# A change to a kernel

A Trainium2 kernel in raw Bass. Each change is traced through the code before it is run; then its result is given, and at the end why.

## The inputs

From the reference program:

~~~python
kernel_name = 'mk_xattn_ffn_d2_seqx_r4_552c55'
~~~

The reference program's inputs, by name, type and shape:

~~~text
x: float32 [4, 512, 256]
ctx_1024: float32 [4, 1601, 256]
mask_BxSxS2_bk1: bool [4, 512, 1601]
L0_xattn_W_kv: float32 [256, 512]
L0_xattn_b_kv: float32 [512]
L0_xattn_W_q: float32 [256, 256]
L0_xattn_b_q: float32 [256]
L0_xattn_W1: float32 [256, 1024]
L0_xattn_b1: float32 [1024]
L0_xattn_W2: float32 [1024, 256]
L0_xattn_b2: float32 [256]
L0_ffn_norm_w: float32 [256]
L0_ffn_gate_w: float32 [8, 256]
L0_ffn_gate_b: float32 [8]
L0_ffn_mlp1_w: float32 [8, 512, 256]
L0_ffn_mlp1_b: float32 [8, 512]
L0_ffn_mlp2_w: float32 [8, 256, 256]
L0_ffn_mlp2_b: float32 [8, 256]
L1_xattn_Wq: float32 [256, 1024]
L1_xattn_Wk: float32 [256, 1024]
L1_xattn_Wv: float32 [256, 1024]
L1_xattn_Wo: float32 [1024, 256]
L1_xattn_bo: float32 [256]
L1_ffn_router_w: float32 [256, 64]
L1_ffn_router_b: float32 [64]
L1_ffn_w1: float32 [64, 256, 64]
L1_ffn_b1: float32 [64, 64]
L1_ffn_w2: float32 [64, 64, 256]
L1_ffn_b2: float32 [64, 256]
L1_ffn_sw1: float32 [2, 256, 512]
L1_ffn_sb1: float32 [2, 512]
L1_ffn_sw2: float32 [2, 512, 256]
L1_ffn_sb2: float32 [2, 256]
~~~

## The kernel

This version passes the check below. Parts that the changes do not touch are left out, as marked.

~~~python
from contextlib import ExitStack
import concourse.bass as bass
from concourse import mybir
F32 = mybir.dt.float32
BF16 = mybir.dt.bfloat16
F32R = mybir.dt.float32r
U8 = mybir.dt.uint8
I32 = mybir.dt.int32
U32 = mybir.dt.uint32
ACT = mybir.ActivationFunctionType
ALU = mybir.AluOpType
AX = mybir.AxisListType
P = 128
B, S, D = 4, 512, 256
S2 = 1601
KD = D // P
QT = S // P
NT = B * QT
S2P = S2 + 1
KT = -(-S2 // P)
# ... lines 21 to 45 left out
def _place(table, parts):
    at = 0
# ... lines 48 to 58 left out
def build_program(nc, x, ctxT, ctx, mask, cols, rows, l0_wqT, l0_wkT, l0_wv, l0_w1, l0_w2, gate_wT,
                  mlp1, mlp2, mlp1_bT, mlp2_b, l1_wp, router_w, l1_w1, l1_w2, l1_b2, out):
    with ExitStack() as ctx_all:
        def sem(name):
            return ctx_all.enter_context(nc.semaphore(name))
        def keep(name, shape, dt=F32):
            return ctx_all.enter_context(nc.sbuf_tensor(name, shape, dt))
        def arena():
            stack = ExitStack()
            def sb(name, shape, dt=F32):
                return stack.enter_context(nc.sbuf_tensor(name, shape, dt))
            return stack, sb
        X = keep("X", [P, NT, D])
        ident = keep("ident", [P, P])
        halfneg = keep("halfneg", [P, NT])
        C = keep("C", [P, NCOLS])
        R = keep("R", [P, NROWS])
        stT, sb = arena()
        ZT = sb("ZT", [P, B, 2, KD, S], F32R)
# ... lines 78 to 83 left out
        Z = keep("Z", [P, QT, D])
# ... lines 85 to 96 left out
        PS = ctx_all.enter_context(nc.psum_tensor("PS", [P, 8, 512], F32))
# ... lines 98 to 138 left out
        a_cT = sb("a_cT", [P, KD, S2])
# ... lines 140 to 143 left out
        a_c = [sb(f"a_c{h}", [P, KD, S2P], F32R) for h in range(2)]
        a_raw_nat = sb("a_raw_nat", [P, KT, D])
        a_nat = [sb(f"a_nat{h}", [P, KT, D], F32R) for h in range(2)]
        a_w = [sb(f"a_w{h}", [P, 2, KD, D], F32R) for h in range(2)]
        a_qb = sb("a_qb", [P, KD])
        a_p = sb("a_p", [P, S2])
        a_pt = [sb(f"a_pt{h}", [P, KT, P], F32R) for h in range(2)]
        a_un = sb("a_un", [P, 2, D])
        a_cs = sb("a_cs", [P, NT])
        fl_m = sb("fl_m", [P, QT, S2], U8)
        a_mx = sb("a_mx", [P, QT])
        a_nm = sb("a_nm", [P, QT])
        a_nb = sb("a_nb", [P, QT])
# ... lines 157 to 159 left out
        with ExitStack() as first_use:
            a_raw = first_use.enter_context(nc.sbuf_tensor("a_raw", [P, 3, KD, D], F32))
# ... lines 162 to 262 left out
        g_cr = sb("g_cr", [P, KD, S2])
        g_c = [sb(f"g_c{h}", [P, KD, S2P], F32R) for h in range(2)]
        g_mu = sb("g_mu", [P, QT, S2], U8)
        memG = attn_memory("g_", S2, [(P * j, min(P, S2 - P * j)) for j in range(KT)], 1)
# ... lines 267 to 271 left out
        LN = {k: sem("ln_" + k) for k in ("moments", "ve", "rstd", "z", "turned", "hi", "lo", "shift", "h",
# ... lines 273 to 276 left out
        def wait_past(eng, s, value):
            if isinstance(value, int) and value <= 0:
                return
            eng.wait_ge(s, value)
# ... lines 281 to 290 left out
        def ln_moments(dve, s, batches):
            L = LN
            first, done = s * NT + batches[0] * QT, s * NT + batches[-1] * QT + QT
            cols_of = slice(batches[0] * QT, batches[-1] * QT + QT)
            for b in batches:
                for n in range(b * QT, b * QT + QT):
                    dve.bn_stats(st[:, n, :], X[:, n, :]).then_inc(L["moments"], 1)
            dve.wait_ge(L["moments"], first + done)
            for b in batches:
                for n in range(b * QT, b * QT + QT):
                    dve.bn_aggr(mv[:, n, :], st[:, n, :]).then_inc(L["moments"], 1)
            dve.wait_ge(L["moments"], 2 * done)
            dve.tensor_scalar(ve[:, cols_of], mv[:, cols_of, 1], LN_EPS, None, ALU.add).then_inc(L["ve"], len(batches))
        def ln_rstd(pool, s, batches):
            cols_of = slice(batches[0] * QT, batches[-1] * QT + QT)
# ... lines 306 to 308 left out
        def ln_stats(dve, s, b):
            for n in range(b * QT, b * QT + QT):
                dve.bn_stats(st[:, n, :], X[:, n, :]).then_inc(LN["moments"], 1)
        def ln_aggregate(dve, s, b):
            dve.wait_ge(LN["moments"], 2 * (s * NT + b * QT) + QT)
            for n in range(b * QT, b * QT + QT):
                dve.bn_aggr(mv[:, n, :], st[:, n, :]).then_inc(LN["moments"], 1)
            dve.wait_ge(LN["moments"], 2 * (s * NT + b * QT) + 2 * QT)
        def ln_variance(dve, s, b):
            cols_of = slice(b * QT, b * QT + QT)
            dve.tensor_scalar(ve[:, cols_of], mv[:, cols_of, 1], LN_EPS, None, ALU.add).then_inc(LN["ve"], 1)
        def ln_scale(dve, s, b, tiles=range(QT)):
            dve.wait_ge(LN["rstd"], s * B + b + 1)
            wait_past(dve, LN["turned"], (s * B + b) * 2)
            for i in tiles:
                n = b * QT + i
                dve.tensor_scalar(Z[:, i, :], X[:, n, :], mv[:, n, 0:1], rs[:, n:n + 1], ALU.subtract, ALU.mult
                                  ).then_inc(LN["z"], 1)
        def ln_turn(pe, s, b, j, bank, rms=False, freed=2):
# ... lines 328 to 330 left out
            src, at = (e_H, b * QT + 2 * j) if rms else (Z, 2 * j)
            for i in range(2):
                for k in range(KD):
                    last = pe.transpose(PS[:, bank, k * D + i * P:k * D + (i + 1) * P],
                                        src[:, at + i, k * P:(k + 1) * P], ident[:, :])
# ... lines 336 to 338 left out
        def ln_places(s, b, j, bank):
            at = slice(j * 2 * P, (j + 1) * 2 * P)
            return [ZT[:, turned_place(s, b), h, :, at] for h in range(2)], PS[:, bank, :].rearrange("p (k t) -> p k t", k=KD)
        def ln_high(act, s, b, j, bank):
            parts, ps = ln_places(s, b, j, bank)
            act.wait_ge(LN["turned"], (s * B + b) * 2 + j + 1)
            act.activation(parts[0], ps, ACT.Copy).then_inc(LN["hi"], 1)
        def ln_low(dve, s, b, j, bank):
            parts, ps = ln_places(s, b, j, bank)
            dve.wait_ge(LN["hi"], (s * B + b) * 2 + j + 1)
            dve.tensor_tensor(parts[1], ps, parts[0].bitcast(F32), ALU.subtract).then_inc(LN["lo"], 1)
        def ln_dve(dve, s, after=None, batches=range(B)):
            ln_moments(dve, s, batches)
            for b in batches:
                ln_scale(dve, s, b)
# ... lines 354 to 357 left out
        def ln_pe(pe, s, after=None, batches=range(B)):
# ... lines 359 to 363 left out
        def ln_act(act, s, after=None, batches=range(B)):
            for b in batches:
                for j in range(2):
                    ln_high(act, s, b, j, 6 + j)
                if after:
                    after(b)
        def wait_blocks(eng, s):
            eng.wait_ge(LN["lo"], 2 * B * (s + 1))
        A = {k: sem("a_" + k) for k in (
            "w_in", "wv_in", "wp", "nat_hi", "nat_lo", "w_hi", "w_lo", "pad", "ctxT_in", "nat_in", "ctx_hi", "ctx_lo",
            "qp", "qp_hi", "qp_lo", "csum", "s", "own", "nb", "exp", "norm", "t", "t_out_act", "t_out_dve", "u", "ut",
            "u_hi", "u_lo", "o", "o_hi", "o_lo")}
        TG = [(0, 4), (4, 4), (8, 4), (12, 1)]
# ... lines 377 to 384 stand in the diff
            def load_x(b):
                sp.dma_start(X[:, b * QT:(b + 1) * QT, :], x[b].rearrange("(i p) d -> p i d", p=P)).then_inc(x_in[b], 16)
            def load_turned(b):
                wait_past(sp, A["ctx_lo"], b * KD)
                sp.dma_start(a_cT[:, :, :], ctxT[b].rearrange("(k p) s -> p k s", p=P)).then_inc(A["ctxT_in"], 16)
            def load_plain(b):
                wait_past(sp, A["nat_lo"], b * len(TG))
                sp.dma_start(a_raw_nat[:, 0:KT - 1, :],
                             ctx[b, 0:(KT - 1) * P].rearrange("(t p) d -> p t d", p=P)).then_inc(A["nat_in"], 16)
                sp.dma_start(a_raw_nat[0:KLAST, KT - 1, :], ctx[b, (KT - 1) * P:S2]).then_inc(A["nat_in"], 16)
# ... lines 395 to 398 left out
            for j, w in enumerate((l0_wqT, l0_wkT)):
                sp.dma_start(a_raw[:, j, :, :], w.rearrange("(k p) n -> p k n", p=P)).then_inc(A["w_in"], 16)
# ... lines 401 to 405 left out
            sp.dma_start(a_raw[:, 2, :, :], l0_wv.rearrange("(k p) n -> p k n", p=P)).then_inc(A["wv_in"], 16)
# ... lines 407 to 411 left out
            sp.wait_ge(A["pad"], 3)
# ... lines 413 to 424 left out
        def a_pe(pe):
            def fold_weights():
                pe.wait_ge(A["w_in"], 32)
                for m in range(KD):
                    for k in range(KD):
                        last = pe.matmul(PS[:, 4, m * D:(m + 1) * D], a_raw[:, 0, k, m * P:(m + 1) * P], a_raw[:, 1, k, :],
                                         start=k == 0, stop=k == KD - 1)
                last.then_inc(A["wp"], 1)
            def fold_biases():
                pe.wait_ge(const_in, 16)
                for m in range(KD):
                    for k in range(KD):
                        last = pe.matmul(PS[:, 5, m:m + 1], a_raw[:, 1, k, m * P:(m + 1) * P], col("bq", k),
                                         start=k == 0, stop=k == KD - 1)
                last.then_inc(A["wp"], 1)
                pe.wait_ge(A["pad"], 4)
                for k in range(KD):
                    pe.matmul(PS[:, 2, 0:D], a_bk[:, k, :], a_raw[:, 0, k, :], start=k == 0, stop=k == KD - 1)
# ... lines 443 to 445 left out
            def project(b):
                pe.wait_ge(LN["lo"], b * 2 + 2)
                pe.wait_ge(A["w_lo"], 1)
                for m in range(KD):
                    for k in range(KD):
                        last = split_matmul(pe, PS[:, q_banks(b)[m], :], [w[:, 0, k, m * P:(m + 1) * P] for w in a_w],
                                            [ZT[:, turned_place(0, b), h, k, :] for h in range(2)], k == 0, k == KD - 1)
                    last.then_inc(A["qp"], 1)
            def attend(n):
                pe.wait_ge(A["t_out_dve"], (n + 1) * len(TG))
                wait_past(pe, A["norm"], n - 1)
                for g, (t0, nt) in enumerate(TG):
                    pe.wait_ge(A["nat_lo"], n // QT * len(TG) + g + 1)
                    for t in range(t0, t0 + nt):
                        w = P if t < KT - 1 else KLAST
                        last = split_matmul(pe, PS[:, 6, n % 2 * D:(n % 2 + 1) * D], [p[0:w, t, :] for p in a_pt],
                                            [c[0:w, t, :] for c in a_nat], t == 0, t == KT - 1)
                last.then_inc(A["u"], 1)
            def turn_attended(n):
                pe.wait_ge(A["norm"], n + 1)
                wait_past(pe, A["u_lo"], n)
                for k in range(KD):
                    last = pe.transpose(PS[:, 7, k * P:(k + 1) * P], a_un[:, n % 2, k * P:(k + 1) * P], ident[:, :])
                last.then_inc(A["ut"], 1)
            def output(b):
                pe.wait_ge(A["u_lo"], b * QT + QT)
                pe.wait_ge(A["w_lo"], 4)
                pe.wait_ge(A["t_out_dve"], (b + 1) * QT * len(TG))
                for m in range(KD):
                    for k in range(KD):
# ... lines 476 to 486 stand in the diff
                            pe.wait_ge(LN["lo"], (b + 1) * 2 + 2)
                        if i == 3:
                            pe.wait_ge(A["qp_lo"], (b + 2) * KD)
                    at = slice(CW * c, CW * c + CW + 2)
                    for k in range(KD):
                        last = split_matmul(pe, PS[:, c, 0:CW + 2], [ZT[:, b, h, k, i * P:(i + 1) * P] for h in range(2)],
                                            [a[:, k, at] for a in a_c], k == 0, k == KD - 1)
                last.then_inc(A["s"], 1)
            fold_weights()
            for j in range(2):
                ln_turn(pe, 0, 0, j, 6 + j)
            fold_biases()
# ... lines 499 to 508 stand in the diff
                    attend(n - 1)
                pe.wait_ge(A["exp"], 2 * n + 1)
                if i == 1 and b:
                    pe.wait_ge(A["o_lo"], b * KD)
                for g, (t0, nt) in enumerate(TG):
                    if g == 3:
                        pe.wait_ge(A["exp"], 2 * n + 2)
# ... lines 516 to 522 stand in the diff
                if b + 1 < B:
                    if i == 1:
                        for j in range(2):
                            ln_turn(pe, 0, b + 1, j, 2 + j)
                    if i == 2:
                        project(b + 1)
            m_hidden(pe, 0)
            attend(NT - 1)
            m_hidden(pe, 1)
            turn_attended(NT - 1)
            output(B - 1)
        def a_act(act):
            def product():
                act.wait_ge(A["wp"], 1)
                act.activation(a_w[0][:, 0, :, :], PS[:, 4, :].rearrange("p (k d) -> p k d", k=KD), ACT.Copy
                               ).then_inc(A["w_hi"], 1)
            def queries_back(b):
                if turned_place(0, b) == b:
                    act.wait_ge(A["qp"], (b + 1) * KD)
                act.wait_ge(A["w_lo"], 2)
                for m in range(KD):
                    act.wait_ge(A["qp"], b * KD + m + 1)
                    act.activation(ZT[:, b, 0, m, :], PS[:, q_banks(b)[m], :], ACT.Identity, bias=a_qb[:, m:m + 1]
                                   ).then_inc(A["qp_hi"], 1)
            def context(b, k):
                act.wait_ge(A["ctxT_in"], b * 16 + 16)
                act.activation(a_c[0][:, k, 0:S2], a_cT[:, k, :], ACT.Copy).then_inc(A["ctx_hi"], 1)
            def attended(n):
                act.wait_ge(A["ut"], n + 1)
                act.wait_ge(A["t_out_dve"], min(n + 2, NT) * len(TG))
                act.activation(a_u[0][:, :, n % QT * P:(n % QT + 1) * P],
                               PS[:, 7, 0:KD * P].rearrange("p (k t) -> p k t", k=KD), ACT.Copy).then_inc(A["u_hi"], 1)
            def output(b):
                for m in range(KD):
                    act.wait_ge(A["o"], b * KD + m + 1)
                    act.activation(ZT[:, b, 0, m, :], PS[:, 4 + m, :], ACT.Identity,
                                   bias=col("bv", m)).then_inc(A["o_hi"], 1)
            def plain_high(b):
                act.wait_ge(A["nat_in"], b * 32 + 32)
                wait_past(act, A["u"], b * QT)
                for t0, nt in TG:
                    w = P if t0 + nt < KT else KLAST
                    act.activation(a_nat[0][0:w, t0:t0 + nt, :], a_raw_nat[0:w, t0:t0 + nt, :], ACT.Copy
                                   ).then_inc(A["nat_hi"], 1)
            def flags(n):
                b, i = n // QT, n % QT
                act.wait_ge(flag_in, b * 16 + 16)
                for at, into in ((slice(0, W0), fl_a), (slice(W0, S2), fl_b)):
                    act.activation(fl_m[:, i, at], fl_m[:, i, at], ACT.Copy, accum_out=into[:, n:n + 1]
# ... lines 572 to 576 left out
                context(0, k)
            queries_back(0)
            plain_high(0)
            act.wait_ge(A["wv_in"], 32)
            act.activation(a_w[0][:, 1, :, :], a_raw[:, 2, :, :], ACT.Copy).then_inc(A["w_hi"], 1)
            for n in range(NT):
                b, i = n // QT, n % QT
                if i == QT - 1 and b + 1 < B:
                    act.wait_ge(A["s"], n + 1)
                    for k in range(KD):
                        context(b + 1, k)
# ... lines 588 to 596 stand in the diff
                wait_past(act, A["u"], n)
                for g, (t0, nt) in enumerate(TG):
                    w = P if t0 + nt < KT else KLAST
# ... lines 600 to 606 stand in the diff
                    if i == 1:
                        for j in range(2):
                            ln_high(act, 0, b + 1, j, 2 + j)
                    if i == 2:
                        queries_back(b + 1)
                if i == 0 and b:
                    plain_high(b)
                if n in DENSE_AT:
                    dense_high(act, DENSE_AT.index(n))
                flags(n)
            m_gelu(act, 0)
# ... lines 618 to 620 left out
        def a_pool(pool):
            ln_rstd(pool, 0, [0])
            pool.memset(a_c[0][:, :, S2:S2P].bitcast(F32), 0.0).then_inc(A["pad"], 1)
            pool.memset(a_c[1][:, :, S2:S2P].bitcast(F32), 0.0).then_inc(A["pad"], 1)
            pool.memset(e_zero[:, :], 0.0).then_inc(A["pad"], 1)
            pool.wait_ge(const_in, 16)
            pool.tensor_copy(a_bk[:, :, :], C[:, COLS["bk"][0]:COLS["bk"][0] + KD].unsqueeze(2).to_broadcast([P, KD, P])
                             ).then_inc(A["pad"], 1)
# ... lines 629 to 632 left out
        def a_dve(dve):
            def product():
                dve.wait_ge(A["w_hi"], 1)
                dve.tensor_tensor(a_w[1][:, 0, :, :], PS[:, 4, :].rearrange("p (k d) -> p k d", k=KD),
                                  a_w[0][:, 0, :, :].bitcast(F32), ALU.subtract).then_inc(A["w_lo"], 1)
            def queries_back(b):
                for m in range(KD):
                    dve.wait_ge(A["qp_hi"], b * KD + m + 1)
                    dve.scalar_tensor_tensor(ZT[:, b, 1, m, :], PS[:, q_banks(b)[m], :], a_qb[:, m:m + 1],
                                             ZT[:, b, 0, m, :].bitcast(F32), ALU.add, ALU.subtract).then_inc(A["qp_lo"], 1)
            def shift(b):
                dve.wait_ge(LN["z"], (b + 1) * QT)
                for i in range(QT):
                    n = b * QT + i
                    wait_past(dve, A["csum"], b * (QT + 1) + i)
                    dve.tensor_tensor_reduce(a_sc[:, :], Z[:, i, :], a_vb[:, 0:D], 1.0, 0.0, ALU.mult, ALU.add,
                                             a_cs[:, n:n + 1]).then_inc(A["csum"], 1)
                dve.wait_ge(A["csum"], b * (QT + 1) + QT)
                at = a_cs[:, b * QT:(b + 1) * QT]
                dve.tensor_scalar(at, at, a_vb[:, D:D + 1], None, ALU.add).then_inc(A["csum"], 1)
            def context(b, k):
                dve.wait_ge(A["ctx_hi"], b * KD + k + 1)
                dve.tensor_tensor(a_c[1][:, k, 0:S2], a_cT[:, k, :], a_c[0][:, k, 0:S2].bitcast(F32),
                                  ALU.subtract).then_inc(A["ctx_lo"], 1)
# ... lines 657 to 662 left out
            def attended(n):
                at = slice(n % QT * P, (n % QT + 1) * P)
                dve.wait_ge(A["u_hi"], n + 1)
                dve.tensor_tensor(a_u[1][:, :, at], PS[:, 7, 0:KD * P].rearrange("p (k t) -> p k t", k=KD),
                                  a_u[0][:, :, at].bitcast(F32), ALU.subtract).then_inc(A["u_lo"], 1)
            def output(b):
                for m in range(KD):
                    dve.wait_ge(A["o_hi"], b * KD + m + 1)
                    dve.scalar_tensor_tensor(ZT[:, b, 1, m, :], PS[:, 4 + m, :], col("bv", m),
                                             ZT[:, b, 0, m, :].bitcast(F32), ALU.add, ALU.subtract).then_inc(A["o_lo"], 1)
            def moments(b):
                dve.wait_ge(x_in[b], 16)
                ln_moments(dve, 0, [b])
            def plain_low(b, g):
                t0, nt = TG[g]
                w = P if t0 + nt < KT else KLAST
                dve.wait_ge(A["nat_hi"], b * len(TG) + g + 1)
                dve.tensor_tensor(a_nat[1][0:w, t0:t0 + nt, :], a_raw_nat[0:w, t0:t0 + nt, :],
                                  a_nat[0][0:w, t0:t0 + nt, :].bitcast(F32), ALU.subtract).then_inc(A["nat_lo"], 1)
            moments(0)
            ln_scale(dve, 0, 0)
            product()
            dve.wait_ge(A["wp"], 2)
            dve.tensor_copy(a_qb[:, :], PS[:, 5, 0:KD]).then_inc(A["w_lo"], 1)
            for j in range(2):
                ln_low(dve, 0, 0, j, 6 + j)
            dve.wait_ge(A["pad"], 2)
            for k in range(KD):
                context(0, k)
            dve.wait_ge(A["wp"], 3)
            dve.tensor_copy(a_vb[:, :], PS[:, 2, 0:D + 1]).then_inc(A["w_lo"], 1)
            queries_back(0)
            dve.wait_ge(A["w_lo"], 3)
            shift(0)
            plain_low(0, 0)
            plain_low(0, 1)
# ... lines 699 to 705 stand in the diff
                dve.tensor_scalar(a_nm[:, i:i + 1], a_mx[:, i:i + 1], cs, -1.0, ALU.add,
                                  ALU.mult).then_inc(A["own"], 1)
                dve.wait_ge(A["own"], 4 * n + 2)
                dve.tensor_tensor(a_nb[:, i:i + 1], a_nm[:, i:i + 1], cs, ALU.add).then_inc(A["nb"], 1)
# ... lines 710 to 715 stand in the diff
                if i == QT - 1 and b + 1 < B:
                    for k in range(KD):
                        context(b + 1, k)
                if i == 1 and b:
                    output(b - 1)
                dve.wait_ge(A["exp"], 2 * n + 2)
                dve.tensor_tensor(a_lt[:, i:i + 1], a_l[:, i:i + 1], a_p[:, 4 * CW:S2], ALU.add
                                  ).then_inc(A["own"], 1)
                dve.wait_ge(A["own"], 4 * n + 3)
# ... lines 725 to 735 stand in the diff
                if b + 1 < B:
                    if i == 1:
                        for j in range(2):
# ... lines 739 to 752 stand in the diff
                if n in DENSE_AT:
                    dense_low(dve, DENSE_AT.index(n))
                if n in B2_AT:
                    dve.wait_ge(A["wv_in"], 32)
                    for bb in range(2 * B2_AT.index(n), 2 * B2_AT.index(n) + 2):
                        dve.wait_ge(LN["z"], (bb + 1) * QT)
                        dve.tensor_tensor(X[:, bb * QT:(bb + 1) * QT, :], X[:, bb * QT:(bb + 1) * QT, :],
                                          row("b2").unsqueeze(1).to_broadcast([P, QT, D]), ALU.add).then_inc(bias_added, 1)
                if b + 2 < B:
                    if i == 1:
                        moments(b + 2)
                    if i == 2:
                        dve.wait_ge(A["csum"], (b + 2) * (QT + 1))
                        ln_scale(dve, 0, b + 2)
                        shift(b + 2)
# ... lines 768 to 772 left out
        def mask_flag_dve(dve):
            dve.wait_ge(flag_red, 2 * NT)
            dve.tensor_reduce(fl_s[:, 0:1], fl_a[:, :], AX.X, ALU.min).then_inc(flag_sum, 1)
            dve.tensor_reduce(fl_s[:, 1:2], fl_b[:, :], AX.X, ALU.max).then_inc(flag_sum, 1)
# ... lines 777 to 780 left out
            dve.tensor_tensor(fl_a[:, 0:1], fl_s[:, 1:2], fl_s[:, 0:1], ALU.subtract).then_inc(flag_sum, 1)
# ... lines 782 to 784 left out
        def ffn_sems(tag, *own):
            return {k: sem(tag + "_" + k) for k in ("w_in", "w1_hi", "w2_hi", "w_lo", "h", "h_hi", "h_lo", "y", *own)}
        SPLIT_AT = 1
        def split_act(act, F, mem):
            def split(g, wpar):
                act.wait_ge(F["w_in"], g * 32 + 32)
                wait_past(act, F["y"], (g - 1) * B)
                act.activation(mem["w1"][wpar][0][:, :, :], mem["w1r"][:, :, :], ACT.Copy).then_inc(F["w1_hi"], 1)
# ... lines 793 to 799 left out
        def split_dve(dve, F, mem):
            def split(g, wpar):
                dve.wait_ge(F["w1_hi"], g + 1)
                dve.tensor_tensor(mem["w1"][wpar][1][:, :, :], mem["w1r"][:, :, :],
                                  mem["w1"][wpar][0][:, :, :].bitcast(F32), ALU.subtract).then_inc(F["w_lo"], 1)
                dve.wait_ge(F["w2_hi"], g + 1)
                dve.tensor_tensor(mem["w2"][wpar][1][:, :, :], mem["w2r"][:, :, :],
                                  mem["w2"][wpar][0][:, :, :].bitcast(F32), ALU.subtract).then_inc(F["w_lo"], 1)
            return split
        def dense_high(act, g):
            act.wait_ge(M["w_in"], g * 32 + 32)
            if g:
                act.wait_ge(A["ctx_lo"], B * KD)
                act.wait_ge(A["csum"], B * (QT + 1))
                for i in range(GR):
                    act.wait_ge(SP_[f"z_in{i}"], 16)
            act.activation(memM["w1"][g][0][:, :, :], memM["w1r"][:, :, :], ACT.Copy).then_inc(M["w1_hi"], 1)
            act.activation(memM["w2"][g][0][:, :, :], memM["w2r"][:, :, :], ACT.Copy).then_inc(M["w2_hi"], 1)
        def dense_low(dve, g):
            dve.wait_ge(M["w1_hi"], g + 1)
            dve.tensor_tensor(memM["w1"][g][1][:, :, :], memM["w1r"][:, :, :], memM["w1"][g][0][:, :, :].bitcast(F32),
                              ALU.subtract).then_inc(M["w_lo"], 1)
            dve.wait_ge(M["w2_hi"], g + 1)
            dve.tensor_tensor(memM["w2"][g][1][:, :, :], memM["w2r"][:, :, :], memM["w2"][g][0][:, :, :].bitcast(F32),
                              ALU.subtract).then_inc(M["w_lo"], 1)
# ... lines 825 to 827 left out
        def high_hidden(eng, F, mem, u, b, m, KTH, ready, source_unit=None):
            eng.wait_ge(ready, (u if source_unit is None else source_unit) * KTH + m + 1)
            wait_past(eng, F["y"], u - 1)
            if eng is nc.scalar:
                i = eng.activation(mem["h"][b % 2][0][:, m, :], mem["hf"][:, m, :], ACT.Copy)
# ... lines 833 to 835 left out
        def low_hidden(eng, F, mem, u, b, m, KTH):
            eng.wait_ge(F["h_hi"], u * KTH + m + 1)
            eng.tensor_tensor(mem["h"][b % 2][1][:, m, :], mem["hf"][:, m, :],
                              mem["h"][b % 2][0][:, m, :].bitcast(F32), ALU.subtract).then_inc(F["h_lo"], 1)
# ... lines 840 to 842 left out
        BR = {k: sem("br_" + k) for k in ("w_in", "w_hi", "w_lo", "lt", "lt_out", "lg", "own", "sig", "wt",
# ... lines 844 to 862 left out
        def attn_sems(tag):
            return {k: sem("c" + tag + k) for k in (
                "w_in", "w_hi", "w_lo", "q", "q_hi", "q_lo", "k", "k_hi", "k_lo", "v", "v_out", "s", "min", "exp", "rl",
                "norm", "t", "t_out_act", "t_out_dve", "u", "u_hi", "u_lo", "y", "x", "ctx_in", "ctx_hi", "ctx_lo",
                "mask_in", "mask", "pad", "qk_in", "wo_in", "wv_in")}
# ... lines 868 to 871 left out
        def early_in(n):
            return [(k, which, i) for k, (which, i, at) in enumerate(EARLY) if at == n]
        def early_load(sp, k):
# ... lines 875 to 882 left out
            if which == "ctx":
                sp.dma_start(c_cr[:, :, :], ctxT[i, :, W0:S2].rearrange("(k p) s -> p k s", p=P)).then_inc(PF["ctx_in"], 16)
# ... lines 885 to 896 left out
        def early_high(act, k, which, i):
# ... lines 898 to 903 left out
            act.activation(into[0], raw, ACT.Copy).then_inc(PF["hi"], 1)
        def early_low(pool, k, which, i):
            raw, into = early_places(which, i)
            pool.wait_ge(PF["hi"], k + 1)
            pool.tensor_tensor(into[1], raw, into[0].bitcast(F32), ALU.subtract).then_inc(PF["lo"], 1)
        def early_mask(sp, b):
            sp.dma_start(c_mu[b % 2][:, :, :], mask[b, :, W0:S2].rearrange("(i p) s -> p i s", p=P)
                         ).then_inc(PF["mask_in"], 16)
        def m_sync(sp, g):
            wait_past(sp, M["w_lo"], g * 2)
# ... lines 914 to 966 left out
        def m_hidden(pe, v, tick=None):
            b, g = v // 2, v % 2
            pe.wait_ge(M["w_lo"], g * 2 + 2)
            pe.wait_ge(A["o_lo"], (b + 1) * KD)
            for m in range(4):
# ... lines 972 to 975 left out
                for k in range(KD):
                    last = split_matmul(pe, PS[:, m, :], [w[:, k, m * P:(m + 1) * P] for w in memM["w1"][g]],
                                        [ZT[:, b, h, k, :] for h in range(2)], k == 0, k == KD - 1)
# ... lines 979 to 981 left out
        def m_gelu(act, v, ms=range(4)):
            for m in ms:
                act.wait_ge(M["h"], v * 4 + m + 1)
                wait_past(act, M["h_lo"], (v - 1) * 4 + m + 1)
                act.activation(memM["hf"][:, m, :], PS[:, m, :], ACT.Gelu, bias=col("b1", v % 2 * 4 + m)
# ... lines 987 to 1003 left out
        def gather(pool, b):
# ... lines 1005 to 1008 left out
            for k in range(2):
                for i in range(QT):
                    at = e_at[:, b // 2, k, b % 2 * QT + i:b % 2 * QT + i + 1]
                    pool.indirect_dma_start(rows_of[:, k, i, :], None, ys[b // 2][:, :],
                                            bass.IndirectOffsetOnAxis(ap=at, axis=0)).then_inc(SP_[f"moved{b % 2}"], 16)
# ... lines 1014 to 1017 left out
        def mb_pe(pe):
# ... lines 1019 to 1037 left out
            def logits(b):
                pe.wait_ge(LN["lo"], (B + b) * 2 + 2)
                pe.wait_ge(BR["w_lo"], 1)
# ... lines 1041 to 1070 left out
            def m_tick(t):
# ... lines 1072 to 1074 left out
                for b in range(2):
                    at = t - 16 * b
# ... lines 1077 to 1179 left out
        def mb_act(act):
            def logits_out(b):
                act.wait_ge(BR["lt"], b + 1)
                wait_past(act, BR["lg"], b)
                act.activation(b_lt[:, :], PS[0:E0, 7, :], ACT.Identity,
                               bias=col("gate_b", 0)[0:E0]).then_inc(BR["lt_out"], 1)
# ... lines 1186 to 1189 left out
            def z_add(b, tiles=range(QT)):
                act.wait_ge(LN["shift"], b + 1)
# ... lines 1192 to 1221 left out
            def out_of(q):
                act.wait_ge(SP_["y"], q + 1)
                wait_past(act, SP_[f"stored{q % NY}"], 16 * (q // NY))
                act.activation(e_y[q % NY][:, :], PS[:, 4 + q % 2, 0:D], ACT.Copy).then_inc(SP_["y_out"], 1)
# ... lines 1226 to 1254 left out
            act.activation(b_gate[0][:, :, :], b_gate_raw[:, :, :], ACT.Copy).then_inc(BR["w_hi"], 1)
# ... lines 1256 to 1295 left out
        def tables(pool):
            pool.wait_ge(M["w_lo"], 4)
# ... lines 1298 to 1348 left out
        def mb_dve(dve):
# ... lines 1350 to 1360 left out
            def moments(b):
                at = slice(b * QT, (b + 1) * QT)
                ln_stats(dve, 1, b)
                ln_aggregate(dve, 1, b)
                dve.tensor_scalar(ve2[:, 0, :], mv[:, at, 1], LN_EPS, None, ALU.add)
                dve.tensor_scalar(ve2[:, 1, :], mv[:, at, 1], 1.0 + RMS_EPS, LN_EPS * RMS_EPS, ALU.mult, ALU.add
                                  ).then_inc(LN["ve"], 1)
# ... lines 1368 to 1373 left out
            def normalised_twice(b):
# ... lines 1375 to 1380 left out
                dve.scalar_tensor_tensor(e_ac[:, b, 1, :], mv[:, b * QT:(b + 1) * QT, 0], -1.0, rs2[:, 0, :], ALU.mult, ALU.mult
                                         ).then_inc(LN["shift"], 1)
# ... lines 1383 to 1385 left out
            def two_greatest(b):
# ... lines 1387 to 1395 left out
                dve.tensor_tensor(b_d[:, bt], b_top[:, :, 0], b_top[:, :, 1], ALU.subtract).then_inc(BR["own"], 1)
# ... lines 1397 to 1401 left out
                dve.tensor_copy(b_if[:, :, :], b_ix[:, :, 0:2]).then_inc(BR["own"], 1)
# ... lines 1403 to 1419 left out
            def block_counts(g):
# ... lines 1421 to 1426 left out
                dve.tensor_reduce(e_nb[:, :], e_cmp[:, :], AX.X, ALU.add).then_inc(SP_["planned"], 1)
# ... lines 1428 to 1430 left out
            def slots(g):
# ... lines 1432 to 1438 left out
                dve.tensor_reduce(e_pf[:, :, :], e_sel[:, :, :, :], AX.X, ALU.add).then_inc(SP_["planned"], 1)
                dve.wait_ge(SP_["planned"], s + 3)
                dve.tensor_copy(e_at[:, g, :, :], e_pf[:, :, :]).then_inc(SP_["planned"], 1)
            def owners(g):
# ... lines 1443 to 1449 left out
                dve.scalar_tensor_tensor(e_hot[:, g, :], e_n[0:E0, 0:NB], e_cs[:, 0:1], e_ge[:, :], ALU.is_ge,
                                         ALU.subtract).then_inc(SP_["planned"], 1)
# ... lines 1452 to 1457 left out
                dve.tensor_scalar(e_wk[:, bt, :], e_wr[:, bt, :], 1.0 / ALPHA, None, ALU.mult).then_inc(BR["own"], 1)
# ... lines 1459 to 1533 left out
            dve.wait_ge(BR["w_hi"], 1)
            dve.tensor_tensor(b_gate[1][:, :, :], b_gate_raw[:, :, :], b_gate[0][:, :, :].bitcast(F32),
                              ALU.subtract).then_inc(BR["w_lo"], 1)
# ... lines 1537 to 1580 left out
        DM = ffn_sems("d", "act", "mul", "wb_in0", "wb_in1")
        attn_done = sem("attn_done")
        DR = {k: BR[k] for k in ("w_in", "w_hi", "w_lo", "lt", "lt_out", "lg", "wt", "wt_out")}
        DR |= {k: sem("dr_" + k) for k in ("one", "max", "exp", "own", "sel", "w", "stored0", "stored1")}
# ... lines 1585 to 1593 left out
        def d_first_low(dve, layer):
            dve.wait_ge(DM[f"w{layer}_hi"], 1)
            dve.tensor_tensor(memD[f"w{layer}"][0][1][:, :, :], memD[f"w{layer}r"][:, :, :],
                              memD[f"w{layer}"][0][0][:, :, :].bitcast(F32), ALU.subtract).then_inc(DM["w_lo"], 1)
        def d_hidden(pe, u, ms=range(4)):
            g, b = u // B, u % B
            if b == 0:
                pe.wait_ge(DM["w_lo"], g * 2 + 1 if u == 0 else g * 2 + 2)
# ... lines 1602 to 1609 left out
        def d_silu(act, u, ms=range(4)):
            b1 = COLS["l1_b1"][0] + u // B * 4
            for m in ms:
                act.wait_ge(DM["h"], u * 4 + m + 1)
                wait_past(act, DM["h_lo"], (u - 1) * 4 + m + 1)
                act.activation(memD["hf"][:, m, :], PS[:, m, :], ACT.Silu,
                               bias=C[:, b1 + m:b1 + m + 1]).then_inc(DM["act"], 1)
        def d_sync(sp):
            sp.dma_start(d_rw_raw[:, :, :], router_w.rearrange("(k p) e -> p k e", p=P)).then_inc(DR["w_in"], 16)
            sp.dma_start(d_b2[:, :], l1_b2).then_inc(DR["w_in"], 16)
            def weights(g):
                sp.wait_ge(DM["w_lo"], g * 2)
# ... lines 1622 to 1645 left out
        def d_pe(pe):
            def second(u):
                g, b = u // B, u % B
                pe.wait_ge(DM["h_lo"], u * 4 + 4)
                if u == 0:
                    pe.wait_ge(DM["w_lo"], 2)
# ... lines 1652 to 1665 left out
            def logits(b):
                if b == 0:
                    pe.wait_ge(LN["lo"], 2 * B * 4)
                    pe.wait_ge(DR["w_lo"], 2)
# ... lines 1670 to 1676 left out
            def turn_logits(b):
                pe.wait_ge(DR["lt_out"], B + b + 1)
                wait_past(pe, DR["exp"], b * QT)
# ... lines 1680 to 1703 left out
        def d_act(act):
            split = split_act(act, DM, memD)
            def logits_out(b):
# ... lines 1707 to 1709 left out
                act.activation(d_lt[b % 2][:, :], PS[0:E1, 6, :], ACT.Identity,
                               bias=col("router_b", 0)[0:E1]).then_inc(DR["lt_out"], 1)
            def exponentials(b):
                act.wait_ge(DR["max"], b + 1)
                for i in range(QT):
                    n = b * QT + i
                    act.activation(d_pr[:, n, :], d_turned(b)[:, i * E1:(i + 1) * E1], ACT.Exp,
                                   bias=d_nm[:, n:n + 1], accum_out=d_sm[:, n:n + 1]).then_inc(DR["exp"], 1)
            def weights_out(b):
                act.wait_ge(DR["wt"], b + 1)
                act.activation(d_wT[b][0:E1, :], PS[0:E1, 6, :], ACT.Copy).then_inc(DR["wt_out"], 1)
            for u in range(DU):
                g, b = u // B, u % B
                d_silu(act, u, range(2, 4) if u == 0 else range(4))
                if u == 0:
                    act.wait_ge(DR["w_in"], 64)
                    act.activation(d_rw[0][:, :, :], d_rw_raw[:, :, :], ACT.Copy).then_inc(DR["w_hi"], 1)
# ... lines 1727 to 1751 left out
        def d_dve(dve):
            split = split_dve(dve, DM, memD)
            def greatest(b):
                dve.wait_ge(DR["lg"], B + b + 1)
                dve.tensor_reduce(d_nm[:, b * QT:(b + 1) * QT], d_turned(b).rearrange("p (i e) -> p i e", e=E1),
                                  AX.X, ALU.max, negate=True).then_inc(DR["max"], 1)
            def weights(b):
                ts = slice(b * QT, (b + 1) * QT)
                own = b * (3 * QT + 3)
                dve.wait_ge(DR["exp"], b * QT + QT)
# ... lines 1762 to 1771 left out
                dve.tensor_reduce(d_ts[:, ts], d_top[:, ts, :], AX.X, ALU.add).then_inc(DR["own"], 1)
# ... lines 1773 to 1792 left out
            for u in range(DU):
# ... lines 1794 to 1805 left out
                if u == 0:
                    ln_moments(dve, 3, [B - 1])
                    dve.wait_ge(DR["w_hi"], 2)
                    dve.tensor_tensor(d_rw[1][:, :, :], d_rw_raw[:, :, :], d_rw[0][:, :, :].bitcast(F32),
                                      ALU.subtract).then_inc(DR["w_lo"], 1)
# ... lines 1811 to 1837 left out
        def c_sync(sp, m, F, fast=False):
            if fast:
                for b in range(B):
                    sp.dma_start(c_mu[:, b * QT:(b + 1) * QT, :],
                                 mask[b, :, W0:S2].rearrange("(i p) s -> p i s", p=P)).then_inc(F["mask_in"], 16)
                for b in range(B):
                    wait_past(sp, F["ctx_lo"], b)
                    sp.dma_start(c_cr[:, :, :], ctxT[b, :, W0:S2].rearrange("(k p) s -> p k s", p=P)
                                 ).then_inc(F["ctx_in"], 16)
            def head_pair(pair):
                wait_past(sp, F["w_lo"], pair)
                sp.dma_start(m["wr"][:, :, :], l1_wp[pair]).then_inc(F["w_in"], 16)
                if not fast:
                    def batch(b):
                        it = pair * B + b
                        wait_past(sp, F["ctx_lo"], it)
# ... lines 1854 to 1870 left out
        def c_pe(pe, m, F, fast=False):
            nb = m["sbufs"]
            TB = 2 if fast else 6
# ... lines 1874 to 1876 left out
            def start(pair):
                pe.wait_ge(F["w_lo"], pair + 1)
                settle(pe)
                if fast:
                    pe.wait_ge(F["ctx_lo"], B)
            def unit(it, b):
                zb = [ZT[:, bass.ds(b, 1), h, :, :] for h in range(2)]
                cc = [c[:, b, :, :] for c in c_c] if fast else g_c
                if not fast:
                    pe.wait_ge(F["ctx_lo"], it + 1)
# ... lines 1887 to 1911 left out
                def scores(n):
                    h, i = n // QT, n % QT
                    if fast:
                        pe.wait_ge(F["min"], it * 8 + n - 1) if n >= 2 else pe.wait_ge(F["min"], it * 8)
                    else:
                        wait_past(pe, F["min"], it * 8 + n)
                    if n == 0:
                        pe.wait_ge(F["q_lo"], it + 1)
                        pe.wait_ge(F["k_lo"], it * nch + nch)
                    for c0, cw in chunks(m):
                        o = PS[:, n % 2, 0:cw] if fast else sall[:, c0:c0 + cw]
                        last = split_matmul(pe, o, [q[h * DH:(h + 1) * DH, i * P:(i + 1) * P] for q in m["q"]],
                                            [k[h * DH:(h + 1) * DH, c0:c0 + cw] for k in m["k"]])
                    last.then_inc(F["s"], 1)
                def turn(n):
                    pe.wait_ge(F["norm"], it * 8 + n + 1)
                    for g, (t0, nt) in enumerate(tg):
                        if fast:
                            wait_past(pe, F["t_out_dve" if n % 2 == 0 else "t_out_act"], it * 4 + n // 2)
# ... lines 1931 to 1939 left out
                def attend(heads):
                    if fast:
                        pe.wait_ge(F["t_out_dve"], it * 4 + 4)
                        pe.wait_ge(F["t_out_act"], it * 4 + 4)
# ... lines 1944 to 1975 left out
        def c_act(act, m, F, fast=False):
            if fast:
                for b in range(B):
                    act.wait_ge(F["ctx_in"], 16 * b + 16)
                    act.activation(c_c[0][:, b, :, :], c_cr[:, :, :], ACT.Copy).then_inc(F["ctx_hi"], 1)
            def start(pair):
                act.wait_ge(F["w_in"], pair * 16 + 16)
                wait_past(act, F["y"], pair * B)
                act.activation(m["w"][0][:, :, :], m["wr"][:, :, :], ACT.Copy).then_inc(F["w_hi"], 1)
            def unit(it, b):
                nch = len(chunks(m))
                if not fast:
                    act.wait_ge(F["ctx_in"], it * 16 + 16)
                    wait_past(act, F["y"], it)
                    act.activation(g_c[0][:, :, 0:S2], g_cr[:, :, :], ACT.Copy).then_inc(F["ctx_hi"], 1)
                act.wait_ge(F["q"], it + 1)
                wait_past(act, F["s"], it * 8)
                act.activation(m["q"][0][:, :], PS[:, 4, :], ACT.Copy, scale=-DH ** -0.5).then_inc(F["q_hi"], 1)
                for n, (c0, cw) in enumerate(chunks(m)):
                    act.wait_ge(F["k"], it * nch + n + 1)
                    act.activation(m["k"][0][:, c0:c0 + cw], PS[:, 5, 0:cw], ACT.Copy).then_inc(F["k_hi"], 1)
                def turned(n):
# ... lines 1998 to 2000 left out
                    act.activation(m["pt"][0:kw, n // QT, :, (n % QT) * P:(n % QT + 1) * P],
                                   PS[0:kw, 3, :].rearrange("p (t q) -> p t q", q=P), ACT.Copy
                                   ).then_inc(F["t_out_act"], 1)
                def attended(h, count):
# ... lines 2005 to 2007 left out
                    act.activation(m["u"][0][hs, :], PS[hs, 7, :], ACT.Copy).then_inc(F["u_hi"], 1)
                ngr = len(tile_groups(m))
                for n in range(8):
# ... lines 2011 to 2016 left out
                    act.activation(m["pr"][n % np_][:, :], m["sm"][n % 2][:, :], ACT.Exp, bias=m["mn"][:, n:n + 1],
                                   scale=-1.0, accum_out=m["l"][:, n:n + 1]).then_inc(F["exp"], 1)
# ... lines 2019 to 2026 left out
        def c_pool(pool, m, F, fast=False):
            if not fast:
                pool.memset(g_c[0][:, :, S2:S2P].bitcast(F32), 0.0).then_inc(F["pad"], 1)
                pool.memset(g_c[1][:, :, S2:S2P].bitcast(F32), 0.0).then_inc(F["pad"], 1)
# ... lines 2031 to 2042 left out
        def c_dve(dve, m, F, fast=False):
            if fast:
                for b in range(B):
                    dve.wait_ge(F["ctx_hi"], b + 1)
                    dve.tensor_tensor(c_c[1][:, b, :, :], c_cr[:, :, :], c_c[0][:, b, :, :].bitcast(F32),
                                      ALU.subtract).then_inc(F["ctx_lo"], 1)
                dve.wait_ge(F["mask"], B)
            dve.wait_ge(bo_added, B)
            def start(pair):
                dve.wait_ge(F["w_hi"], pair + 1)
                dve.tensor_tensor(m["w"][1][:, :, :], m["wr"][:, :, :], m["w"][0][:, :, :].bitcast(F32),
                                  ALU.subtract).then_inc(F["w_lo"], 1)
            def unit(it, b):
                nch, ngr = len(chunks(m)), len(tile_groups(m))
                if not fast:
                    dve.wait_ge(F["pad"], 2)
                    dve.wait_ge(F["ctx_hi"], it + 1)
                    dve.tensor_tensor(g_c[1][:, :, 0:S2], g_cr[:, :, :], g_c[0][:, :, 0:S2].bitcast(F32),
                                      ALU.subtract).then_inc(F["ctx_lo"], 1)
                dve.wait_ge(F["q_hi"], it + 1)
                dve.scalar_tensor_tensor(m["q"][1][:, :], PS[:, 4, :], -DH ** -0.5, m["q"][0][:, :].bitcast(F32),
                                         ALU.mult, ALU.subtract).then_inc(F["q_lo"], 1)
                for n, (c0, cw) in enumerate(chunks(m)):
                    dve.wait_ge(F["k_hi"], it * nch + n + 1)
                    dve.tensor_tensor(m["k"][1][:, c0:c0 + cw], PS[:, 5, 0:cw], m["k"][0][:, c0:c0 + cw].bitcast(F32),
                                      ALU.subtract).then_inc(F["k_lo"], 1)
                for n, (t0, nt) in enumerate(v_groups(m)):
# ... lines 2070 to 2073 left out
                    dve.tensor_copy(m["v"][0:kw, t0:t0 + nt, :],
                                    PS[0:kw, 6, 0:nt * P].rearrange("p (t n) -> p t n", t=nt)).then_inc(F["v_out"], 1)
# ... lines 2076 to 2207 left out
        def w_pe(pe, F):
# ... lines 2209 to 2245 left out
            def scores(s):
                u, i = s // QT, s % QT
                wait_past(pe, F["min"], 2 * s)
                if i == 0:
                    pe.wait_ge(F["q_lo"], u + 1)
                    pe.wait_ge(F["k_lo"], u + 1)
                for n, (a, c) in enumerate([(0, 0), (0, 1), (1, 0)]):
                    for h in range(2):
                        hs = slice(h * DH, (h + 1) * DH)
                        last = pe.matmul(PS[:, BS + h, 0:WIN], c_q[u % 2][a][hs, i * P:(i + 1) * P], c_k[u % 2][c][hs, :],
                                         start=n == 0, stop=n == 2)
                        if n == 2:
                            last.then_inc(F["s"], 1)
# ... lines 2259 to 2452 left out
                dve.tensor_tensor(into[1], raw, into[0].bitcast(F32), ALU.subtract).then_inc(F["w_lo"], 1)
# ... lines 2454 to 2712 left out
~~~

## The check

Each version is built for the chip and then run in the instruction-level simulator with its race detector on. The run must end, and the outputs must be finite and agree with the reference within bounds. A version can fail by a data race, a semaphore race, a deadlock, NaN or inf, wrong values, a read of memory that it has not written, or a refusal by the build. The simulator fills memory that was never written with NaN and refuses most reads of bytes that still belong to an earlier tile.

## Change 1, to the kernel above

~~~diff
--- before.py
+++ after.py
@@ -377,8 +377,10 @@
         DENSE_AT = [2 * QT + 1, 3 * QT + 2]
         B2_AT = [2 * QT + 2, 3 * QT + 1]
         TB = [(4, 0), (5, 0), (0, 0), (7, KD * P)]
-        def turned_probabilities(g, w=P):
-            bank, at = TB[g]
+        def score_banks(n):
+            return slice(4, 8) if n == 0 else slice(0, 4)
+        def turned_probabilities(n, g, w=P):
+            bank, at = (6, 0) if n == 0 and g == 2 else TB[g]
             return PS[0:w, bank, at:at + TG[g][1] * P].rearrange("p (t q) -> p t q", q=P)
         CW = (S2 - 1) // 4
         def a_sync(sp):
@@ -476,11 +478,31 @@
                         last = split_matmul(pe, PS[:, 4 + m, :], [w[:, 1, k, m * P:(m + 1) * P] for w in a_w],
                                             [u[:, k, :] for u in a_u], k == 0, k == KD - 1)
                     last.then_inc(A["o"], 1)
+            def first_scores():
+                def products(a, c, last):
+                    for bank in range(4):
+                        at = slice(CW * bank, CW * bank + CW + 2)
+                        for k in range(KD):
+                            mm = pe.matmul(PS[:, 4 + bank, 0:CW + 2], ZT[:, 0, a, k, 0:P], a_c[c][:, k, at],
+                                           start=a + c + k == 0, stop=last and k == KD - 1)
+                    return mm
+                pe.wait_ge(A["qp_hi"], KD)
+                pe.wait_ge(A["ctx_hi"], KD)
+                pe.wait_ge(A["pad"], 2)
+                pe.wait_ge(A["w_lo"], 2)
+                products(0, 0, False)
+                pe.wait_ge(A["ctx_lo"], KD)
+                products(0, 1, False)
+                pe.wait_ge(A["qp_lo"], KD)
+                products(1, 0, True).then_inc(A["s"], 1)
             def scores(n):
                 b, i = n // QT, n % QT
-                wait_past(pe, A["exp"], 2 * n)
+                if n == 1:
+                    pe.wait_ge(A["w_lo"], 3)
+                else:
+                    wait_past(pe, A["exp"], 2 * n)
                 for c in (1, 0, 2, 3):
-                    if c == 0 and n:
+                    if c == 0 and n > 1:
                         pe.wait_ge(A["t_out_dve"], (n - 1) * len(TG) + 3)
                     if c == 2 and b + 1 < B and n:
                         if i == 2:
@@ -499,10 +521,14 @@
             project(0)
             for n in range(NT):
                 b, i = n // QT, n % QT
-                if i == 0:
+                if i == 0 and b:
                     pe.wait_ge(A["qp_lo"], (b + 1) * KD)
                     pe.wait_ge(A["ctx_lo"], b * KD + KD)
-                scores(n)
+                if n == 0:
+                    first_scores()
+                    scores(1)
+                elif n > 1:
+                    scores(n)
                 if i == 1 and b:
                     output(b - 1)
                 if n:
@@ -516,7 +542,7 @@
                         wait_past(pe, A["u_lo"], n - 1)
                     for t in range(t0, t0 + nt):
                         w = P if t < KT - 1 else KLAST
-                        last = pe.transpose(turned_probabilities(g, w)[:, t - t0, :], a_p[:, t * P:t * P + w], ident[:, :])
+                        last = pe.transpose(turned_probabilities(n, g, w)[:, t - t0, :], a_p[:, t * P:t * P + w], ident[:, :])
                     last.then_inc(A["t"], 1)
                 if n:
                     turn_attended(n - 1)
@@ -588,9 +614,9 @@
                 act.wait_ge(A["nb"], n + 1)
                 if n:
                     act.wait_ge(A["t"], n * len(TG))
-                act.activation(a_p[:, 0:4 * CW].rearrange("p (c s) -> p c s", c=4), PS[:, 0:4, 0:CW], ACT.Exp,
+                act.activation(a_p[:, 0:4 * CW].rearrange("p (c s) -> p c s", c=4), PS[:, score_banks(n), 0:CW], ACT.Exp,
                                bias=a_nb[:, i:i + 1], accum_out=a_l[:, i:i + 1]).then_inc(A["exp"], 1)
-                act.activation(a_p[:, 4 * CW:S2], PS[:, 3, CW:CW + 1], ACT.Exp, bias=a_nb[:, i:i + 1]
+                act.activation(a_p[:, 4 * CW:S2], PS[:, score_banks(n).stop - 1, CW:CW + 1], ACT.Exp, bias=a_nb[:, i:i + 1]
                                ).then_inc(A["exp"], 1)
                 if i == 1 and b:
                     output(b - 1)
@@ -600,7 +626,7 @@
                     act.wait_ge(A["t"], n * len(TG) + g + 1)
                     if g == 3:
                         wait_past(act, A["ut"], n)
-                    act.activation(a_pt[0][0:w, t0:t0 + nt, :], turned_probabilities(g, w), ACT.Copy).then_inc(A["t_out_act"], 1)
+                    act.activation(a_pt[0][0:w, t0:t0 + nt, :], turned_probabilities(n, g, w), ACT.Copy).then_inc(A["t_out_act"], 1)
                 if n:
                     attended(n - 1)
                 if b + 1 < B:
@@ -699,7 +725,7 @@
             for n in range(NT):
                 b, i = n // QT, n % QT
                 dve.wait_ge(A["s"], n + 1)
-                dve.tensor_reduce(a_mx[:, i:i + 1], PS[:, 0:4, 0:CW + 1], AX.XY, ALU.max).then_inc(A["own"], 1)
+                dve.tensor_reduce(a_mx[:, i:i + 1], PS[:, score_banks(n), 0:CW + 1], AX.XY, ALU.max).then_inc(A["own"], 1)
                 dve.wait_ge(A["own"], 4 * n + 1)
                 cs = a_cs[:, n:n + 1]
                 dve.wait_ge(A["csum"], (b + 1) * (QT + 1))
@@ -710,6 +736,10 @@
                 if n == 0:
                     plain_low(0, 2)
                     plain_low(0, 3)
+                if n == 1:
+                    moments(1)
+                if n == 2:
+                    shift(1)
                 if i == 1 and b:
                     plain_low(b, 2)
                     plain_low(b, 3)
@@ -725,11 +755,18 @@
                 dve.reciprocal(a_rl[:, i:i + 1], a_lt[:, i:i + 1]).then_inc(A["own"], 1)
                 if n:
                     normalise(n - 1)
+                if n == 0:
+                    dve.wait_ge(A["w_hi"], 2)
+                    dve.tensor_tensor(a_w[1][:, 1, :, :], a_raw[:, 2, :, :], a_w[0][:, 1, :, :].bitcast(F32),
+                                      ALU.subtract).then_inc(A["w_lo"], 1)
+                if n == 1:
+                    dve.wait_ge(A["csum"], QT + 1)
+                    ln_scale(dve, 0, 1)
                 wait_past(dve, A["u"], n)
                 for g, (t0, nt) in enumerate(TG):
                     w = P if t0 + nt < KT else KLAST
                     dve.wait_ge(A["t_out_act"], n * len(TG) + g + 1)
-                    dve.tensor_tensor(a_pt[1][0:w, t0:t0 + nt, :], turned_probabilities(g, w),
+                    dve.tensor_tensor(a_pt[1][0:w, t0:t0 + nt, :], turned_probabilities(n, g, w),
                                       a_pt[0][0:w, t0:t0 + nt, :].bitcast(F32), ALU.subtract).then_inc(A["t_out_dve"], 1)
                 if n:
                     attended(n - 1)
@@ -739,14 +776,6 @@
                             ln_low(dve, 0, b + 1, j, 2 + j)
                     if i == 2:
                         queries_back(b + 1)
-                if n == 0:
-                    moments(1)
-                    dve.wait_ge(A["csum"], QT + 1)
-                    ln_scale(dve, 0, 1)
-                    shift(1)
-                    dve.wait_ge(A["w_hi"], 2)
-                    dve.tensor_tensor(a_w[1][:, 1, :, :], a_raw[:, 2, :, :], a_w[0][:, 1, :, :].bitcast(F32),
-                                      ALU.subtract).then_inc(A["w_lo"], 1)
                 if i == 0 and b:
                     plain_low(b, 0)
                     plain_low(b, 1)
~~~

### Trace

1. The hunks, in order.
 - Hunk 1: `score_banks(n)` gives banks 4-7 for n=0 and 0-3 otherwise. `turned_probabilities` takes n and puts group 2 of n=0 in bank 6, column 0, instead of bank 0.
 - Hunk 2: new `first_scores` writes banks 4-7 on PE, with waits on `qp_hi`, `ctx_hi`, `pad`, `w_lo`, `ctx_lo`, `qp_lo`. `scores(1)` waits for `w_lo` 3, and the bank-0 wait needs n > 1.
 - Hunk 3: the PE loop issues `first_scores` and `scores(1)` at n=0, nothing at n=1, `scores(n)` from n=2.
 - Hunks 4, 5, 6: the transpose target, the ACT exponentials, and the ACT copy out of PSUM follow the new banks.
 - Hunk 7: the DVE maximum follows the new banks.
 - Hunk 8: `moments(1)` goes to n=1 and `shift(1)` to n=2.
 - Hunk 9: the low part of `a_w[1][:, 1]` moves earlier in n=0; `ln_scale(dve, 0, 1)` goes to n=1; the DVE probability subtraction uses the new bank.
 - Hunk 10: the old n=0 block is removed.

2. Constants: KT=13, KLAST=65, KD=2, QT=4, NT=16, CW=400. A score bank holds 402 fp32, below 512. Bank 3 of the four reads `a_c` columns 1200:1602, and S2P=1602, so nothing is out of bounds. The ACT slice `score_banks(0).stop - 1` is 7, column 400, which is context position 1600. For n>0 it is 3, as before.

3. Accumulation in `first_scores`. `start=a + c + k == 0` is true only for the first product, k=0, once in each bank. Later passes (0,1) and (1,0) add. Does interleaving four banks clear a partial sum? The Trainium skill's PSUM page says `first_mm` clears only the bank with the output, on the quadrants written. The four groups are in four banks, so each keeps its bits. Each gets six products: high by high, high by low, low by high. `stop` falls on the last.

4. Operands of `first_scores`. Q high is `ZT[:, 0, 0, m, :]`, written by ACT `queries_back(0)` and covered by `qp_hi` 2. Context high is covered by `ctx_hi` 2, and its pad column, with that of `a_c[1]`, by the two Pool memsets and `pad` 2. PE had also waited for `pad` 4 in `fold_biases`. Context low is covered by `ctx_lo` 2, Q low by `qp_lo` 2. Each wait stands before the pass that uses the data.

5. Former users of banks 4-7. Bank 4: the folded product is read by ACT and by DVE `product`, which gives `w_lo` 1. Bank 5: read by `dve.tensor_copy(a_qb[:, :], PS[:, 5, 0:KD])`, which gives `w_lo` 2, and `pe.wait_ge(A["w_lo"], 2)` covers it. Banks 6 and 7: the layer-norm transposes, read by `ln_high` then `ln_low`; `project(0)` waits for `LN["lo"]` 2, earlier on PE.

6. Are the banks of `project(0)` among 4-7? `first_scores` writes after `qp_hi` 2 only, while DVE may still read the projection until `qp_lo` 2. `q_banks` is left out. The printed waits bear on it: `project` waits only for `w_lo` 1, so bank 5 (released at 2) and bank 2 (released at 3) would already be unsafe for b=0. That excludes 2 and 5, but not 4, 6 or 7 by itself. No printed line puts the projection in the new range; this remains a residual doubt.

7. `scores(1)` writes banks 1, 0, 2, 3. Bank 2 held the `a_vb` source, whose copy gives `w_lo` 3, and that is waited for. The increments of `w_lo` are all on DVE in the order product, `a_qb`, `a_vb`, then wv, so 3 means the copy. If the projection lay in 0-3, its last reader is covered by the `qp_lo` 2 wait inside `first_scores`. No n=0 group of transposes is in bank 0 now, so dropping the `t_out_dve` wait for n=1 is sound. `wait_past(exp, 2)` is dropped too, since n=0 scores are elsewhere.

8. Transposes of n=0. Group 0 writes bank 4 and group 1 bank 5 after `exp` 1, which follows the maximum (through `nb`) and the four-bank exponential. Group 2 writes bank 6, where the scores have also been read. The second exponential reads bank 7 and may overlap these, but in another bank. Group 3 writes bank 7 only after `exp` 2. ACT and DVE read bank 6 for group 2 through the same function. `attend(0)`, the next writer of bank 6, begins with `pe.wait_ge(A["t_out_dve"], 4)`, so the subtraction of group 2 is over.

9. Trip n=1 on PE: no scores; `attend(0)`; wait for `exp` 3; transposes into 4, 5, 0, 7. Bank 0 holds the n=1 scores, read by `exp` 3. Bank 3, column 400 is read at `exp` 4, waited for at g=3, before `ln_turn(pe, 0, 1, j, 2 + j)` overwrites banks 2 and 3. At n=2, `scores(2)` waits for `exp` 4, for `t_out_dve` 7 before bank 0, and for `LN["lo"]` 4 before bank 2. At n=15 it waits for `exp` 30, as before.

10. Count of `A["s"]`: 1 from `first_scores`, 1 from `scores(1)`, 14 from n=2..15, in PE order; total 16. DVE waits for n+1. ACT `context(1, k)` at n=3 waits for `s` 4, so `a_c` is not overwritten early. The `own` count stays four per trip: maximum, `a_nm`, `a_lt`, reciprocal.

11. Moved DVE work. `moments(1)` at n=1 precedes `moments(2)` at the end of n=1; its waits are 4+8=12 and 16, then `moments(2)` needs 20 and 24. The order of the increments is kept. `ln_scale(dve, 0, 1)` waits for `csum` 5 (Z read by `shift(0)`), `rstd` 2 and `turned` 2. `shift(1)` at n=2 waits for `LN["z"]` 8 and reaches `csum` 10, which `ln_scale(dve, 0, 2)` asks for at the end of n=2; it stands later on DVE. The bias of n=4 asks for 10 also. Between them Z is only read.

12. Can n=1 lock up? DVE `normalise(0)` comes before `ln_scale(1)`; its definition is left out, but its input is `u` 1 from `attend(0)`, which needs `t_out_dve` 4 and `nat_lo` 4, both from DVE's n=0 work. PE then transposes n=1 and `turn_attended(0)` waits for `norm` 1. ACT group 3 needs `ut` 1, which that gives. PE `ln_turn` for batch 1 needs Z, scaled on DVE before its probability loop. `rstd` 2 needs only `ve` 2 from `moments(1)`; the Pool lines are left out. No cycle is visible.

13. The wv low part. It waits for `w_hi` 2, given by ACT before its loop. It precedes DVE's n=0 subtraction, and `output(0)` still waits for `w_lo` 4. `a_raw` is read earlier than before, so reuse of its space gets no new late reader.

14. Same-engine hazards at the moved places: the maximum, `a_nm` and `a_nb` keep their `own` waits; `ln_moments` waits between its dependent stages; `shift` waits on `csum` between uses of `a_sc`. Their neighbours touch other tensors or, in `a_cs`, other columns.

15. Weighing. No printed line gives a fault. The riskiest new access is PE writing n=0 scores to banks 4-7 before `qp_lo`; known readers there are closed by `LN["lo"]` 2 and `pe.wait_ge(A["w_lo"], 2)`. The unseen `q_banks(0)` leaves a data race as the main alternative. The forecast is a pass.

Verdict before the run: it passes the check (chance of passing: 85 in 100).

### Result

The version passed the check. It also gave the right result on a Trainium2 chip.

## Why change 1 passed

A near version failed with a data race:

~~~text
RaceCondition: Single-core race (core 0)
READ(a_raw) without proper synchronization with prior op WRITE(a_u1) which is DVE instruction #68, but this READ is only synchronized with DVE instructions through #67.
Prior Instruction I-6543 : DVE TensorTensor wait:S[a_u_hi]>=1 out=[dt.float32r@a_u1_set:[[1024, 128], [512, 2], [1, 128]]] in=[dt.float32@PS_set+3584:[[4096, 128], [1, 256]], dt.float32@a_u0_set:[[1024, 128], [512, 2], [1, 128]]] op=AluOpType.subtract  update:S[a_u_lo]++1
[cut]
~~~

From that version to this one:

~~~diff
--- before.py
+++ after.py
@@ -756,4 +756,8 @@
                 if n:
                     normalise(n - 1)
+                if n == 0:
+                    dve.wait_ge(A["w_hi"], 2)
+                    dve.tensor_tensor(a_w[1][:, 1, :, :], a_raw[:, 2, :, :], a_w[0][:, 1, :, :].bitcast(F32),
+                                      ALU.subtract).then_inc(A["w_lo"], 1)
                 if n == 1:
                     dve.wait_ge(A["csum"], QT + 1)
@@ -773,8 +777,4 @@
                     if i == 2:
                         queries_back(b + 1)
-                if n == 1:
-                    dve.wait_ge(A["w_hi"], 2)
-                    dve.tensor_tensor(a_w[1][:, 1, :, :], a_raw[:, 2, :, :], a_w[0][:, 1, :, :].bitcast(F32),
-                                      ALU.subtract).then_inc(A["w_lo"], 1)
                 if i == 0 and b:
                     plain_low(b, 0)
~~~

The change could most easily have broken at the read of `a_raw[:, 2, :, :]`. The message shows that `a_u1` shares bytes with `a_raw`. The near version left the wv subtraction under `if n == 1:`, after `attended(n - 1)`. The prior instruction waits `S[a_u_hi]>=1` and updates `a_u_lo`, so it is `attended(0)` writing `a_u[1]`. The late `a_raw` read on the same engine was synchronized only through DVE #67. Likely it would also read wrong data, since those bytes are then overwritten.

This version puts the block under `if n == 0:`, before DVE writes any `a_u`. The later overwrite is ordered too. ACT's `attended(0)` waits `act.wait_ge(A["t_out_dve"], min(n + 2, NT) * len(TG))`, that is 8. Those increments stand after the wv read on DVE, and DVE's write waits `u_hi` 1 behind that ACT instruction. The kernel before the change had the block at the end of trip n=0 and had the same protection.

The bank move holds because `first_scores` waits `w_lo` 2 for bank 5, `project` waits `LN["lo"]` 2 for banks 6 and 7, and `scores(1)` waits `w_lo` 3 for bank 2.

Rule: a read of reused bytes must come before the new owner's write, and be ordered with it. The overlap comes from the message, the order from the code.

The trace in hindsight. The forecast was right. One point in step 6 is false: `project` does not wait for `w_lo` 1 alone. It also waits for `LN["lo"]` 2, which DVE gives after the `a_qb` copy out of bank 5, so bank 5 was not excluded for `q_banks(0)`; bank 2 was, since the `a_vb` copy comes later on DVE. Steps 5 and 7 to 9 decided it by following each PSUM bank to its last reader. Step 13 reached the right place, "reuse of its space gets no new late reader", but named neither `a_u` nor the `t_out_dve` 8 wait that orders the overwrite, so the risk shown by the near version was closed only in part. Step 6 left open whether `q_banks(0)` lies in banks 4 to 7; the clean simulator run makes such an unordered overlap unlikely but does not print the banks. Step 12 rested on the left-out `normalise` and Pool lines; the finished run settles that no deadlock arises there.

To carry over. When a change moves a read of a first-use buffer such as `a_raw` between loop trips, find which later tensor reuses its bytes and check that the read stays before that tensor's first write, with a wait chain that orders the two.
